# A change to a kernel

A Trainium2 kernel in raw Bass. Each change is traced through the code before it is run; then its result is given, and at the end why.

## The inputs

From the reference program:

~~~python
kernel_name = 'mk_perceiver_d1_seqx_r4_9c2898'
~~~

The reference program's inputs, by name, type and shape:

~~~text
x: float32 [16, 64, 1024]
ctx_4096: float32 [16, 1024, 1024]
L0_xattn_x1_scale: float32 [1]
L0_xattn_x1_zp: float32 [1]
L0_xattn_x2_scale: float32 [1]
L0_xattn_x2_zp: float32 [1]
L0_attn_Wqkv: float32 [1024, 1088]
L0_attn_Wo: float32 [1024, 1024]
L0_ffn_weight: float32 [1024, 1024]
L0_ffn_bias: float32 [1024]
L0_ffn_gate_w: float32 [8, 1024]
L0_ffn_in_channel_scale: float32 [8, 1024]
L0_ffn_out_channel_scale: float32 [8, 1024]
~~~

## The kernel

This version passes the check below. Parts that the changes do not touch are left out, as marked.

~~~python
from contextlib import ExitStack
import numpy as np
import concourse.bass as bass
from concourse import mybir
F32 = mybir.dt.float32
F16 = mybir.dt.float16
BF16 = mybir.dt.bfloat16
FP8 = mybir.dt.float8e4
I16 = mybir.dt.int16
I32 = mybir.dt.int32
ALU = mybir.AluOpType
ACT = mybir.ActivationFunctionType
AX = mybir.AxisListType
P = 128
B, S, H = 16, 64, 1024
TILES = B * S // P
NH, D = 32, 32
NQKV = NH * D + 2 * D
KT = H // P
E = 8
HALF = 512
EPS = 1e-5
NEG_INF = -1e30
SCALE = float(D) ** -0.5
C_W, C_LN, C_ATT, C_XS = 256.0, 1024.0, 16.0, 16.0
ITEMS = 8
RING = 4
UNITS = 66
def alibi_table():
    base = 2.0 ** (-2.0 ** (-(np.log2(NH) - 3)))
    slopes = (base ** np.arange(1, NH + 1, dtype=np.float64)).astype(np.float32)
    pos = np.arange(S, dtype=np.float32)
# ... lines 33 to 36 left out
class Step:
    T_ORDER = [("M", "PT00"), ("M", "PT01"), ("M", "PT10"), ("M", "PT11"), ("M", "Ta0"), ("M", "Ta1"),
               ("F", "T10"), ("F", "T11"), ("M", "T20"), ("M", "T21"), ("F", "Tk"), ("M", "rl"),
               ("F", "Tq0"), ("N", "T0"), ("F", "Tq1"), ("M", "rT"), ("M", "is0"), ("M", "is1")]
    def __init__(self, i, j, offset, used):
        self.i, self.j, self.offset, self.used = i, j, offset, used
        fixed = isinstance(i, int)
        self.next = not fixed or i + 1 < TILES
        self.front = not fixed or 0 <= i < TILES
        self.middle = not fixed or 1 <= i <= TILES
        self.back = not fixed or i >= 2
        has = {"N": self.next, "F": self.front, "M": self.middle}
        self.names = [n for r, n in self.T_ORDER if has[r]]
    def parity(self, ahead=0):
# ... lines 51 to 58 stand in the diff
        return (self.used[0] + self.names.index(name)) // 2 + self.used[1]
    def last_bank(self, back):
# ... lines 61 to 63 left out
def plain_step(i):
    n = 0
    for k in range(-1, i):
        has = {"N": k + 1 < TILES, "F": 0 <= k < TILES, "M": 1 <= k <= TILES}
        n += sum(has[r] for r, _ in Step.T_ORDER)
    return Step(i, 0, i, (n, 0))
def loop_step(j, offset):
    first, per = plain_step(1).used[0], len(Step.T_ORDER) // 2
    return Step(j * 2 + offset, j, offset, (first, (j * 2 + (offset - 1)) * per))
class Chain:
    def __init__(self, e, sem, per_round):
        self.e, self.sem, self.per_round = e, sem, per_round
        self.n, self.rounds = 0, 0
    def link(self, ins):
        ins.then_inc(self.sem, 1)
        self.n += 1
        self.e.wait_ge(self.sem, self.rounds + self.n)
def run_steps(e, first_half, second_half, chain=None):
    second_half(plain_step(-1))
    first_half(plain_step(0))
    second_half(plain_step(0))
    first_half(plain_step(1))
    rounds = (TILES - 2) // 2
    start = chain.n if chain else 0
    with e.Fori(0, rounds) as j:
        if chain:
            chain.rounds = j * chain.per_round
        for u in range(2):
            second_half(loop_step(j, 1 + u))
            first_half(loop_step(j, 2 + u))
        if chain:
            assert chain.n - start == chain.per_round, chain.n - start
    if chain:
        chain.n, chain.rounds = start + rounds * chain.per_round, 0
    for i in range(TILES - 1, TILES + 2):
        second_half(plain_step(i))
        if i < TILES + 1:
# ... lines 101 to 104 left out
def build(nc, x, context, s1_in, z1_in, s2_in, z2_in, wqkv, wo, w_t, bias, gate_t, in_scale,
          out_scale, alibi, part_mask, out):
    ctx = ExitStack()
    with ctx:
        def sb(name, shape, dt):
            return ctx.enter_context(nc.sbuf_tensor(name, shape, dt))
        def sem(name):
            return ctx.enter_context(nc.semaphore(name))
# ... lines 113 to 115 left out
        alibi_sb = sb("alibi_sb", [P, NH // 2 * S], F32)
        bias_sb = sb("bias_sb", [P, H], F32)
        gate_sb = sb("gate_sb", [P, KT, E], F32)
        insc = sb("insc", [4 * E, H], F16)
        outsc = sb("outsc", [4 * E, H], F16)
# ... lines 121 to 123 left out
        mask_sb = sb("mask_sb", [4 * E, 2], F32)
# ... lines 125 to 128 left out
        (qS1, qZ1, qS2, qZ2) = (quant[:, k:k + 1] for k in range(4))
        qpar = sb("qpar", [P, 10], F32)
        (qR1, qR2, qZi, qF, qZ2s, qS12, qC, qKf, qT1, qT2) = (qpar[:, k:k + 1] for k in range(10))
# ... lines 132 to 135 left out
        X = [sb(f"X{k}", [P, H], F32) for k in range(2)]
        X2 = sb("X2", [P, H], F32)
# ... lines 138 to 142 left out
        ln2T = sb("ln2T", [P, KT, P], F32)
        attT = [sb(f"attT_{p}", [P, KT, P], F16) for p in ("hi", "lo")]
# ... lines 145 to 148 left out
        Pr = sb("Pr", [P, 2, NH // 2 * S], F32)
        PT = [sb(f"PT_{p}", [P, 2, HALF], F16) for p in ("hi", "lo")]
        tok = sb("tok", [P, H], F32)
# ... lines 152 to 158 left out
        rs = sb("rs", [P, 4], F32)
        rstack = sb("rstack", [P, 4, E], F16)
        rT = sb("rT", [4 * E, P], F16)
        C = ctx.enter_context(nc.psum_tensor("C", [P, 2, HALF], F32))
        T = ctx.enter_context(nc.psum_tensor("T", [P, 2, HALF], F32))
# ... lines 164 to 169 stand in the diff
        s_out = sem("s_out")
        s_init = sem("s_init")
        s_prep = sem("s_prep")
        s_prepa = sem("s_prepa")
# ... lines 174 to 201 left out
        s_an = sem("s_an")
        s_Ta = sem("s_Ta")
        s_tahi = sem("s_tahi")
# ... lines 205 to 222 left out
        s_free = [sem(f"s_free{k}") for k in range(2)]
# ... lines 224 to 232 left out
        pieces = {0: [("qkv", k) for k in range(KT)],
                  1: [("wo", k) for k in range(KT // 2)] + [("ffn", k) for k in range(KT // 2)]}
        def uses(t, c):
            more = 0 if isinstance(t, int) and t == 0 else 2 if isinstance(t, int) and t == 1 else 4
            return t * 2 + (c // RING + more)
        def subtract_max(e, s, h, b):
            rows = Pr[:, b, h * HALF:(h + 1) * HALF].rearrange("p (g k) -> p g k", k=S)
# ... lines 240 to 245 stand in the diff
            def load_piece(slot, use, dst, src):
                at_least(e, s_rf[slot], use)
                e.dma_start(dst, src).then_inc(s_ld[slot], 16)
            e.dma_start(quant[:, 0:1], s1_in.rearrange("(o c) -> o c", o=1).broadcast_to([P, 1]))\
# ... lines 250 to 252 left out
            e.dma_start(quant[:, 2:3], s2_in.rearrange("(o c) -> o c", o=1).broadcast_to([P, 1]))\
                .then_inc(s_quant, 16)
            e.dma_start(quant[:, 3:4], z2_in.rearrange("(o c) -> o c", o=1).broadcast_to([P, 1]))\
                .then_inc(s_quant, 16)
# ... lines 257 to 276 stand in the diff
                            dst, src = ring[:, slot, 0:NQKV], wqkv_v[:, k, :]
                        else:
# ... lines 279 to 291 stand in the diff
                                     fill=1.0, base=0, pattern=[[-1, P]], channel_multiplier=1))
            for m in (*kbd, *vbd):
                link(e.memset(m[:, :, :], 0.0))
# ... lines 295 to 299 left out
            def inv_std(k, t, factor):
# ... lines 301 to 303 left out
                e.tensor_tensor(rstd[k][:, 2:3], rstd[k][:, 1:2], consts[:, factor:factor + 1],
                                ALU.mult).then_inc(s_rstd[k], 1)
            def first_half(s):
                if s.middle:
                    subtract_max(e, s, 0, 1)
                    subtract_max(e, s, 1, 1)
                for n in range(2):
                    if s.back:
                        cols = slice(n * HALF, (n + 1) * HALF)
                        e.wait_ge(s_fe, (s.i - 2) * 2 + n + 1)
                        if n == 0:
                            e.wait_ge(s_x2b, s.i - 1)
                        e.tensor_tensor(X2[:, cols], X2[:, cols], XL[:, cols], ALU.add).then_inc(s_y, 1)
            def second_half(s):
                if s.front:
# ... lines 319 to 329 stand in the diff
                    e.wait_ge(s_row, s.i + 2)
                    nx = X[s.parity(1)]
                    e.tensor_tensor(nx[:, :], nx[:, :], rowsum[:, 1:2].broadcast_to([P, H]), ALU.add)\
                        .then_inc(s_xc, 1)
            run_steps(e, first_half, second_half, chain)
        @block.scalar
        def _(e):
            def hi_part(dst, src, scale, done):
                e.activation(dst, src, ACT.Identity, scale=scale).then_inc(done, 1)
            def load_x(s):
                at_least(e, s_x2, s.i * 2)
                e.dma_start(X[s.parity(1)][:, :], x_v[bass.ds(s.i + 1, 1)].rearrange("o p h -> (o p) h"))\
                    .then_inc(s_x[s.parity(1)], 16)
            def conv(t, c):
                slot, use = c % RING, uses(t, c)
                e.wait_ge(s_ld[slot], (use + 1) * 16)
# ... lines 346 to 355 stand in the diff
                        dst, src, f, sc = Wqkv[0][:, k, :], ring[:, slot, 0:NQKV], ACT.Identity, C_W
                    else:
                        src = ring[:, slot, :].rearrange("p (k n) -> p k n", k=2)
                        dst = (Wo[0] if kind == "wo" else sgn)[:, 2 * k:2 * k + 2, :]
                        f, sc = (ACT.Identity, C_W) if kind == "wo" else (ACT.Sign, 1.0)
                    if kind == "ffn":
                        e.activation(dst, src, f, scale=sc, saturate=False).then_inc(s_rf[slot], 1)
                    else:
                        e.activation(dst, src, f, scale=sc).then_inc(s_whi, 1)
            def exp(s, h, b):
# ... lines 366 to 368 left out
                e.activation(Pr[:, b, cols], Pr[:, b, cols], ACT.Exp).then_inc(s_exp, 1)
# ... lines 370 to 378 left out
            def store(s):
                t = s.i - 2
                e.wait_ge(s_y, t * 2 + 2)
                e.dma_start(out_v[bass.ds(t, 1)].rearrange("o p h -> (o p) h"), X2[:, :])\
                    .then_inc(s_out, 16)
            def pt_hi(s, h, b):
                n = (s.i - 1) * 4 + 2 * h + b
# ... lines 386 to 397 stand in the diff
                if c == 0:
                    at_least(e, s_ffn, (s.i - 1) * 2)
                hi_part(T16[0][:, 4 * c:4 * c + 4, :].rearrange("p k t -> p (k t)"),
                        T[:, s.bank(f"T1{c}"), :], 1.0, s_t1hi)
# ... lines 402 to 406 left out
            def kv_copy(s):
                e.wait_ge(s_qkv, s.i * 3 + 1)
                at_least(e, s_Tq, s.i * 3)
                e.activation(q_sb[:, H:].rearrange("p (r d) -> p r d", r=4),
                             C[:, 0, 0:D].unsqueeze(1).broadcast_to([P, 4, D]), ACT.Identity,
                             scale=dq).then_inc(s_q, 1)
                at_least(e, s_pv, s.i * 4)
                for b in range(2):
                    for h in range(2):
                        last = e.activation(vbd[0][h * S:(h + 1) * S, b, h * D:(h + 1) * D],
                                            C[b * S:(b + 1) * S, 0, D:2 * D], ACT.Identity, scale=dq)
                last.then_inc(s_vhi, 1)
# ... lines 419 to 437 left out
            def t0_copy(s):
# ... lines 439 to 441 left out
                e.activation(aT[:, :, :].rearrange("p k t -> p (k t)"), T[:, bank, :].bitcast(BF16),
                             ACT.Identity).then_inc(s_free[bank], 1)
            def router_exp(s):
                m = s.i - 1
                e.wait_ge(s_nmx, m + 1)
                e.activation(rt[:, E:2 * E], rt[:, 0:E], ACT.Exp, bias=rs[:, 0:1]).then_inc(s_rexp, 1)
# ... lines 448 to 453 left out
            def xs_hi(s, c):
                m = s.i - 1
                e.wait_ge(s_xs, m * 2 + c + 1)
                if c == 0 and s.front:
                    e.wait_ge(s_qkv, s.i * 3 + 3)
# ... lines 459 to 469 stand in the diff
                    conv(s.i, 6)
                if b:
# ... lines 472 to 479 left out
                if f:
                    conv(s.i, 7)
# ... lines 482 to 516 stand in the diff
                    t2_copy(s, 0)
# ... lines 518 to 524 stand in the diff
                if f:
# ... lines 526 to 538 stand in the diff
            chain = Chain(e, s_dve, 2 * LINKS)
            link = chain.link
            def lo_part(dst, src, hi, scale, done):
                if scale == 1.0:
                    e.tensor_tensor(dst, src, hi, ALU.subtract).then_inc(done, 1)
                else:
# ... lines 545 to 558 stand in the diff
            link(e.tensor_tensor(qT1, qF, zfrac[:, 0, 0:1], ALU.subtract))
# ... lines 560 to 580 stand in the diff
                        hi, lo, src = Wqkv[0][:, k, :], Wqkv[1][:, k, :], ring[:, slot, 0:NQKV]
                    else:
                        hi, lo = (w[:, 2 * k:2 * k + 2, :] for w in Wo)
                        src = ring[:, slot, :].rearrange("p (k n) -> p k n", k=2)
                    lo_part(lo, src, hi, C_W, s_rf[slot])
            def stats(k, src, waits):
# ... lines 587 to 591 left out
            def norm(k, t, src, ins_done):
                e.wait_ge(s_rstd[k], t + 1)
# ... lines 594 to 600 stand in the diff
                else:
# ... lines 602 to 607 stand in the diff
                                accum_out=rowsum[:, 0:1]).then_inc(s_a, 1)
                e.wait_ge(s_a, t + 1)
                e.tensor_scalar(rowsum[:, 1:2], rowsum[:, 0:1], qKf, qC, ALU.add, ALU.mult)\
                    .then_inc(s_row, 1)
            def stats0(s):
                e.wait_ge(s_x[s.parity(1)], (s.pair(1) + 1) * 16)
                stats(0, X[s.parity(1)], lambda h: None)
            def clip(t, c):
                slot = c % RING
                e.wait_ge(s_rf[slot], uses(t, c) + 1)
                at_least(e, s_ctx, t * 4 + c // 2 - 1)
                e.tensor_scalar(b16[:, slot, :, :].rearrange("p k n -> p (k n)"), i16[:, c % 2, :],
                                -128.0, 127.0, ALU.max, ALU.min).then_inc(s_clip, 1)
            def x1(s):
                src = X[s.parity()]
                e.wait_ge(s_ctx, s.i * 4 + 4)
                e.wait_ge(s_xc, s.i + 1)
                e.scalar_tensor_tensor(src[:, :], C[:, :, :].rearrange("p a n -> p (a n)"), qS12,
                                       src[:, :], ALU.mult, ALU.add).then_inc(s_x1, 1)
# ... lines 627 to 638 left out
            def v_lo(s):
                e.wait_ge(s_vhi, s.i + 1)
                for b in range(2):
                    for h in range(2):
                        at = (slice(h * S, (h + 1) * S), b, slice(h * D, (h + 1) * D))
                        last = e.scalar_tensor_tensor(vbd[1][at], C[b * S:(b + 1) * S, 0, D:2 * D],
                                                      1.0 / (C_W * C_LN), vbd[0][at],
                                                      ALU.mult, ALU.subtract)
                last.then_inc(s_v, 1)
            def q_lo(s, c):
                e.wait_ge(s_qhi, s.i * 3 + (c + 1) % 3 + 1)
                if c < 2:
                    bank = s.bank(f"Tq{c}")
                    hi, lo = (t[:, :, 4 * c:4 * c + 4, :].rearrange("p b g t -> p g b t") for t in qT)
                    lo_part(lo, T[:, bank, :].rearrange("p (g b t) -> p g b t", b=2, t=S), hi, 1.0,
                            s_free[bank])
                else:
                    bank = s.bank("Tk")
                    for j in range(4):
                        at = (slice(32 * j, 32 * j + 32), slice(None), slice(S * j, S * j + S))
                        last = e.tensor_tensor(kbd[1][at], T[32 * j:32 * j + 32, bank, 0:P]
                                               .rearrange("p (b k) -> p b k", b=2), kbd[0][at],
                                               ALU.subtract)
# ... lines 662 to 667 stand in the diff
                                       ALU.mult, ALU.add).then_inc(s_stt, 1)
            def row_max(s, h, b):
                e.wait_ge(s_stt, (s.i - 1) * 4 + 2 * h + b + 1)
                e.tensor_reduce(mx[:, b, 8 * h:8 * h + 8], Pr[:, b, h * HALF:(h + 1) * HALF]
                                .rearrange("p (g k) -> p g k", k=S), AX.X, ALU.max).then_inc(s_mx, 1)
            def pt_lo(s, h, b):
                bank = s.bank(f"PT{h}{b}")
                e.wait_ge(s_pthi, (s.i - 1) * 4 + 2 * h + b + 1)
                lo_part(PT[1][:, b, :], T[:, bank, :], PT[0][:, b, :], 1.0, s_free[bank])
            def attn_rows(s, h, b):
                n = (s.i - 1) * 4 + 2 * h + b
                e.wait_ge(s_pv, n + 1)
                at_least(e, s_an, n)
                u = R[:, 2 * b + h, 0:4 * UNITS].rearrange("p (u w) -> p u w", w=UNITS)
                link(e.reciprocal(rcp[:, :, :], u[:, :, 2 * D:UNITS]))
                o = tok[:, (2 * b + h) * 256:(2 * b + h + 1) * 256]
                e.tensor_tensor(o.rearrange("p (u h d) -> p u h d", u=4, h=2),
# ... lines 685 to 696 stand in the diff
                e.wait_ge(s_wo, m * 2 + n + 1)
                at_least(e, s_out, m * 16)
                cols = slice(n * HALF, (n + 1) * HALF)
                e.scalar_tensor_tensor(X2[:, cols], R[:, n, :], 1.0 / (C_W * C_ATT), src[:, cols],
                                       ALU.mult, ALU.add).then_inc(s_x2, 1)
            def stats2(s):
                stats(2, X2, lambda h: e.wait_ge(s_x2, (s.i - 1) * 2 + h + 1))
            def norm2(s):
# ... lines 705 to 709 left out
                norm(2, m, X2, lambda ins: ins.then_inc(s_xl2, 1))
            def router_max(s):
                m, bank = s.i - 1, s.bank("rl")
                e.wait_ge(s_rl, m + 1)
                e.tensor_copy(rt[:, 0:E], T[:, bank, 0:E]).then_inc(s_free[bank], 1)
                e.wait_ge(s_free[bank], s.turn("rl") + 1)
                e.tensor_reduce(rs[:, 0:1], rt[:, 0:E], AX.X, ALU.max, negate=True).then_inc(s_nmx, 1)
# ... lines 717 to 737 left out
            def result(s, n):
# ... lines 739 to 742 left out
                e.scalar_tensor_tensor(XL[:, cols], R[:, 2 + n, :], 1.0 / C_XS, XL[:, cols],
                                       ALU.mult, ALU.mult).then_inc(s_fe, 1)
            def first_half(s):
                f, m, b = s.front, s.middle, s.back
                if m:
                    row_max(s, 0, 0)
                    subtract_max(e, s, 0, 0)
# ... lines 750 to 848 stand in the diff
                return bank
            def emptied(s, name):
                e.wait_ge(s_free[s.bank(name)], s.turn(name) + 1)
# ... lines 852 to 855 left out
            def t0(s):
# ... lines 857 to 859 left out
                for k in range(KT):
                    last = e.transpose(T[:, bank, :].bitcast(BF16)[:, k * P:(k + 1) * P],
                                       rows[:, k, :], ident_b[:, :])
                last.then_inc(s_T0, 1)
            def context(t, pair, s=None):
# ... lines 865 to 869 left out
                def products(k, lhs, first, last):
                    for n in range(2):
                        for b in range(2):
                            ins = e.matmul(C[b * S:(b + 1) * S, n, :], lhs(b),
# ... lines 874 to 884 left out
            def transposes(s, name, blocks, done):
                bank = bank_for(s, name)
                for n, src in enumerate(blocks):
                    last = e.transpose(T[:, bank, n * P:(n + 1) * P], src, ident[:, :])
                last.then_inc(done, 1)
            def t1(s):
                e.wait_ge(s_xl1, s.i + 1)
                for c in range(2):
# ... lines 893 to 913 stand in the diff
                if c < 2:
# ... lines 915 to 918 left out
            def scores(s, h, b):
# ... lines 920 to 925 left out
                for half in range(2):
                    pair = 2 * h + half
                    lhs = [t[:, b, 2 * pair:2 * pair + 2, :].rearrange("p g t -> p (g t)") for t in qT]
                    last = split_product(R[:, 2 * b + h, half * 256:(half + 1) * 256],
                                         lhs, [k[:, b, :] for k in kbd], True, True)
                last.then_inc(s_sc, 1)
# ... lines 932 to 939 left out
            def pv(s, h, b):
# ... lines 941 to 950 left out
                for n in range(4):
                    dst = R[:, 2 * b + h, n * UNITS:(n + 1) * UNITS]
# ... lines 953 to 970 stand in the diff
                if k == KT - 1:
                    last.then_inc(s_wo, 1)
# ... lines 973 to 978 left out
            def router(s):
# ... lines 980 to 982 left out
                for k in range(KT):
                    last = e.matmul(T[:, bank, 0:E], ln2T[:, k, :], gate_sb[:, k, :],
                                    start=k == 0, stop=k == KT - 1)
                last.then_inc(s_rl, 1)
# ... lines 987 to 992 left out
            def inscale(s, c):
                bank = bank_for(s, f"is{c}")
# ... lines 995 to 1001 stand in the diff
                                    start=True, stop=True)
                last.then_inc(s_is, 1)
            def outscale(s, n):
                bank = s.last_bank(1 - n)
                e.wait_ge(s_free[bank], s.turns_before(bank))
                if s.middle:
                    e.wait_ge(s_stt, (s.i - 1) * 4 + 2 + n)
                elif n == 0:
                    e.wait_ge(s_x2, TILES * 2)
                ins = e.matmul(R[:, n, :], rT[:, :], outsc[:, n * HALF:(n + 1) * HALF],
                               start=True, stop=True)
                if n == 1:
                    ins.then_inc(s_os, 1)
            def ffn(s, n, ks):
                for k in ks:
                    for part in range(2):
                        last = e.matmul(R[:, 2 + n, :], T16[part][:, k, :],
                                        sgn[:, k, n * HALF:(n + 1) * HALF],
# ... lines 1020 to 1026 stand in the diff
                    outscale(s, 0)
                    ffn(s, 0, low)
# ... lines 1029 to 1038 left out
                    pt(s, 1, 0)
                    pt(s, 1, 1)
# ... lines 1041 to 1080 stand in the diff
                if f:
                    tq(s, 1)
# ... lines 1083 to 1107 left out
    high = (np.arange(4 * E) // E % 2 == 0).astype(np.float32)
# ... lines 1109 to 1117 left out
~~~

## The check

Each version is built for the chip and then run in the instruction-level simulator with its race detector on. The run must end, and the outputs must be finite and agree with the reference within bounds. A version can fail by a data race, a semaphore race, a deadlock, NaN or inf, wrong values, a read of memory that it has not written, or a refusal by the build. The simulator fills memory that was never written with NaN and refuses most reads of bytes that still belong to an earlier tile. The race detector takes semaphore waits and drains, with what follows from them, as order. Queue order serves between TensorE's matmuls and transposes, except in the row-tile case below; on another engine it does not order a compute instruction's write after an earlier compute instruction's read, whatever the distance. It also counts as data races, when nothing orders them, two engines on one PSUM bank and 32-partition quadrant, reads included; two matmuls from different row tiles of one tiling mode into one bank and quadrant; and two Pool instructions in which different Q7 cores both read or both write the same 16 partitions, the cores being counted from each operand's start partition. A wait on an engine's compute instruction covers its earlier compute instructions. Most reads of SBUF or PSUM bytes last written under another tensor's name are refused, padding included.

## Change 1, to the kernel above

~~~diff
--- before.py
+++ after.py
@@ -51,8 +51,8 @@
         return (self.offset + ahead) % 2
     def pair(self, ahead=0):
         return self.j + (self.offset + ahead) // 2
-    def is_step(self, i):
-        return isinstance(self.i, int) and self.i == i
+    def is_step(self, *steps):
+        return isinstance(self.i, int) and self.i in steps
     def bank(self, name):
         return (self.used[0] + self.names.index(name)) % 2
     def turn(self, name):
@@ -164,6 +164,8 @@
         R = ctx.enter_context(nc.psum_tensor("R", [P, 4, HALF], F32))
         s_quant = sem("s_quant")
         s_const = sem("s_const")
+        s_bias = sem("s_bias")
+        s_warm = sem("s_warm")
         s_ld = [sem(f"s_ld{k}") for k in range(RING)]
         s_rf = [sem(f"s_rf{k}") for k in range(RING)]
         s_x = [sem(f"s_x{k}") for k in range(2)]
@@ -240,6 +242,10 @@
             e.wait_ge(s_mx, (s.i - 1) * 4 + 2 * h + b + 1)
             e.tensor_tensor(rows, rows, mx[:, b, 8 * h:8 * h + 8].unsqueeze(2).broadcast_to([P, 8, S]),
                             ALU.subtract).then_inc(s_sub[b], 1)
+        def attT_half(part, h):
+            return attT[part][:, 4 * h:4 * h + 4, :].rearrange("p g (b t) -> p b g t", b=2)
+        in_raw = X2[0:4 * E, :]
+        out_raw = ln2T[0:4 * E, :, :].rearrange("p k t -> p (k t)")
         block = ctx.enter_context(nc.Block())
         @block.sync
         def _(e):
@@ -257,20 +263,15 @@
             def first_half(s):
                 if not s.front:
                     return
+                if s.is_step(1):
+                    e.dma_start(bias_sb[:, :], bias.rearrange("(o n) -> o n", o=1)
+                                .broadcast_to([P, H])).then_inc(s_bias, 16)
                 for c in range(ITEMS):
                     pair, b = divmod(c, 2)
                     src = ctx_v[bass.ds(s.i * 2 + b, 1), :, pair * 2 * H:(pair + 1) * 2 * H]
                     load_piece(c % RING, uses(s.i, c), ring[:, c % RING, :],
                                src.rearrange("o p n -> (o p) n"))
-                if s.is_step(0):
-                    for dst, src in ((alibi_sb[:, :], alibi), (mask_sb[:, :], part_mask),
-                                     (bias_sb[:, :], bias.rearrange("(o n) -> o n", o=1).broadcast_to([P, H])),
-                                     (gate_sb[:, :, :], gate_t.rearrange("(k p) e -> p k e", p=P))):
-                        e.dma_start(dst, src).then_inc(s_const, 16)
-                    for k in range(4):
-                        e.dma_start(Pr[k * E:(k + 1) * E, 0, :], in_scale).then_inc(s_const, 16)
-                        e.dma_start(Pr[k * E:(k + 1) * E, 1, :], out_scale).then_inc(s_const, 16)
-                if any(s.is_step(i) for i in pieces):
+                if s.is_step(*pieces):
                     for n, (kind, k) in enumerate(pieces[s.i]):
                         slot = n % RING
                         if kind == "qkv":
@@ -279,13 +280,21 @@
                             dst = ring[:, slot, :].rearrange("p (k n) -> p k n", k=2)
                             src = (wo_v if kind == "wo" else wt_v)[:, 2 * k:2 * k + 2, :]
                         load_piece(slot, uses(s.i, ITEMS - 1) + 1 + n // RING, dst, src)
+                if s.is_step(0):
+                    for dst, src in ((alibi_sb[:, :], alibi), (mask_sb[:, :], part_mask),
+                                     (gate_sb[:, :, :], gate_t.rearrange("(k p) e -> p k e", p=P))):
+                        e.dma_start(dst, src).then_inc(s_const, 16)
+                    for dst, src in ((in_raw, in_scale), (out_raw, out_scale)):
+                        for k in range(4):
+                            e.dma_start(dst[k * E:(k + 1) * E, :], src).then_inc(s_const, 16)
             run_steps(e, first_half, lambda s: None)
             e.wait_ge(s_out, 16 * TILES)
-        ALL_CONST = 16 * (4 + 8)
+        ALL_CONST = 16 * (3 + 8)
         @block.gpsimd
         def _(e):
             chain = Chain(e, s_pool, 12)
             link = chain.link
+            e.memset(rs[:, 3:4], 0.0).then_inc(s_warm, 1)
             for m in (ident, ident_b, ident_h):
                 link(e.memset(m[:, :], 0.0))
                 link(e.affine_select(out=m[:, :], in_=m[:, :], compare_op=ALU.not_equal,
@@ -319,11 +328,11 @@
                     inv_std(1, s.i, 3)
                 if s.middle:
                     inv_std(2, s.i - 1, 2)
-                    if s.is_step(1):
-                        e.wait_ge(s_const, ALL_CONST)
                 if s.next:
                     inv_std(0, s.i + 1, 2)
                 if s.middle:
+                    if s.is_step(1):
+                        e.wait_ge(s_bias, 16)
                     e.wait_ge(s_xl2, s.i)
                     e.tensor_tensor(X2[:, :], X2[:, :], bias_sb[:, :], ALU.add).then_inc(s_x2b, 1)
                 if s.next:
@@ -346,10 +355,10 @@
                 at_least(e, s_clip, t * ITEMS + c - 1)
                 e.activation(i16[:, c % 2, :], ring[:, slot, :], ACT.Identity, scale=qR2,
                              bias=qZ2s).then_inc(s_rf[slot], 1)
-            def weights(s, wanted):
+            def weights(s, wanted, first=0, count=KT):
                 for n, (kind, k) in enumerate(pieces[s.i]):
                     slot = n % RING
-                    if kind != wanted:
+                    if kind != wanted or not first <= k < first + count:
                         continue
                     e.wait_ge(s_ld[slot], (uses(s.i, ITEMS - 1) + 2 + n // RING) * 16)
                     if kind == "qkv":
@@ -386,12 +395,12 @@
                 e.wait_ge(s_PT, n + 1)
                 at_least(e, s_pv, n - 1)
                 hi_part(PT[0][:, b, :], T[:, s.bank(f"PT{h}{b}"), :], 1.0, s_pthi)
-            def ta_hi(s, b):
+            def ta_hi(s, h):
                 m = s.i - 1
-                e.wait_ge(s_Ta, m * 2 + b + 1)
+                e.wait_ge(s_Ta, m * 2 + h + 1)
                 at_least(e, s_wo, m * 2)
-                e.activation(attT[0][:, :, b * S:(b + 1) * S],
-                             T[:, s.bank(f"Ta{b}"), :].rearrange("p (g t) -> p g t", t=S),
+                e.activation(attT_half(0, h), T[:, s.bank(f"Ta{h}"), :]
+                             .rearrange("p (b g t) -> p b g t", b=2, t=S),
                              ACT.Identity, scale=C_ATT).then_inc(s_tahi, 1)
             def t1_hi(s, c):
                 e.wait_ge(s_T1, s.i * 2 + c + 1)
@@ -459,11 +468,14 @@
                 if c == 0 and not s.front:
                     e.wait_ge(s_ffn, m * 2)
                 hi_part(T16[0][:, 4 * c:4 * c + 4, :], ln2T[:, 4 * c:4 * c + 4, :], 1.0, s_xshi)
-            e.wait_ge(s_prep, 1)
             def prepare_scales():
                 e.wait_ge(s_const, ALL_CONST)
-                e.activation(insc[:, :], Pr[0:4 * E, 0, :], ACT.Identity).then_inc(s_prepa, 1)
-                e.activation(outsc[:, :], Pr[0:4 * E, 1, :], ACT.Identity).then_inc(s_prepa, 1)
+                e.activation(insc[:, :], in_raw, ACT.Identity).then_inc(s_prepa, 1)
+                e.activation(outsc[:, :], out_raw, ACT.Identity).then_inc(s_prepa, 1)
+            e.wait_ge(s_warm, 1)
+            e.activation(rs[:, 2:3], rs[:, 3:4], ACT.Identity)
+            load_x(plain_step(-1))
+            e.wait_ge(s_prep, 1)
             def first_half(s):
                 f, m, b = s.front, s.middle, s.back
                 if f:
@@ -482,35 +494,39 @@
                 if m:
                     pt_hi(s, 1, 0)
                     pt_hi(s, 1, 1)
-                if s.is_step(0):
-                    prepare_scales()
-                    weights(s, "qkv")
-                if s.is_step(1):
-                    weights(s, "wo")
                 if m:
                     ta_hi(s, 0)
                     ta_hi(s, 1)
                 if b:
                     store(s)
                 if s.is_step(1):
-                    weights(s, "ffn")
+                    weights(s, "wo")
             def second_half(s):
                 f, m, n = s.front, s.middle, s.next
-                if n:
+                late = s.is_step(0, 1)
+                early = n and not late
+                if early:
                     conv(s.i + 1, 0)
                     conv(s.i + 1, 1)
-                    if f:
-                        conv(s.i + 1, 2)
+                    conv(s.i + 1, 2)
+                if s.is_step(0):
+                    load_x(s)
+                    weights(s, "qkv", 0, KT // 2)
                 if f:
                     t1_hi(s, 0)
                     t1_hi(s, 1)
+                if s.is_step(0):
+                    weights(s, "qkv", KT // 2)
+                if f:
                     kv_copy(s)
-                if n:
+                if n and not s.is_step(-1, 0):
                     load_x(s)
-                    if not f:
-                        conv(s.i + 1, 2)
+                if s.is_step(1):
+                    weights(s, "ffn")
+                if early:
                     conv(s.i + 1, 3)
-                    conv(s.i + 1, 4)
+                    if f:
+                        conv(s.i + 1, 4)
                 if f:
                     q_copy(s, 0)
                 if m:
@@ -518,7 +534,7 @@
                     t2_copy(s, 1)
                 if f:
                     q_hi(s, 2)
-                if n:
+                if early and f:
                     conv(s.i + 1, 5)
                 if m:
                     router_exp(s)
@@ -526,13 +542,29 @@
                     q_hi(s, 0)
                 if n:
                     t0_copy(s)
+                if s.is_step(-1):
+                    conv(s.i + 1, 4)
+                    conv(s.i + 1, 5)
                 if f:
                     q_copy(s, 1)
+                if late:
+                    conv(s.i + 1, 0)
+                    conv(s.i + 1, 1)
+                if f:
                     q_hi(s, 1)
+                if s.is_step(0):
+                    prepare_scales()
                 if m:
                     rt_copy(s)
+                if late:
+                    conv(s.i + 1, 2)
+                if m:
                     xs_hi(s, 0)
                     xs_hi(s, 1)
+                if late:
+                    conv(s.i + 1, 3)
+                    conv(s.i + 1, 4)
+                    conv(s.i + 1, 5)
             run_steps(e, first_half, second_half)
         @block.vector
         def _(e):
@@ -545,14 +577,15 @@
                     e.scalar_tensor_tensor(dst, src, scale, hi, ALU.mult, ALU.subtract)\
                         .then_inc(done, 1)
             e.wait_ge(s_quant, 4 * 16)
+            link(e.reciprocal(qR2, qS2))
+            link(e.tensor_scalar(qZ2s, qZ2, -128.0, None, ALU.add))
+            e.tensor_tensor(qS12, qS1, qS2, ALU.mult).then_inc(s_prep, 1)
+            e.wait_ge(s_prep, 1)
             link(e.reciprocal(qR1, qS1))
-            link(e.reciprocal(qR2, qS2))
             link(e.tensor_scalar(zi32[:, :], qZ1, 0.0, 255.0, ALU.max, ALU.min))
             link(e.tensor_copy(qZi, zi32[:, :]))
             link(e.tensor_tensor(qF, qZi, qZ1, ALU.subtract))
             link(e.tensor_scalar(zflag[:, :], qF, 0.0, None, ALU.not_equal))
-            link(e.tensor_scalar(qZ2s, qZ2, -128.0, None, ALU.add))
-            link(e.tensor_tensor(qS12, qS1, qS2, ALU.mult))
             link(e.scalar_tensor_tensor(qC, qZ2s, -1.0, qS12, ALU.mult, ALU.mult))
             link(e.tensor_scalar(qKf, qF, float(H), None, ALU.mult))
             link(e.tensor_copy(zfrac[:, 0, :], qF.broadcast_to([P, S])))
@@ -560,21 +593,19 @@
             link(e.tensor_copy(zfrac[:, 1, :], qT1.broadcast_to([P, S])))
             link(e.tensor_tensor(qT2, qT1, zfrac[:, 1, 0:1], ALU.subtract))
             e.tensor_copy(zfrac[:, 2, :], qT2.broadcast_to([P, S])).then_inc(s_prep, 1)
-            e.wait_ge(s_prep, 1)
+            e.wait_ge(s_prep, 2)
             def prepare_scales():
-                for k, sc in enumerate((insc, outsc)):
+                for k, (raw, sc) in enumerate(((in_raw, insc), (out_raw, outsc))):
                     e.wait_ge(s_prepa, k + 1)
-                    link(e.tensor_tensor(Pr[0:4 * E, k, :], Pr[0:4 * E, k, :], sc[:, :], ALU.subtract))
-                    link(e.tensor_scalar(Pr[0:4 * E, k, :], Pr[0:4 * E, k, :], mask_sb[:, 1:2], None,
-                                         ALU.mult))
-                    ins = e.scalar_tensor_tensor(sc[:, :], sc[:, :], mask_sb[:, 0:1],
-                                                 Pr[0:4 * E, k, :], ALU.mult, ALU.add)
+                    link(e.tensor_tensor(raw, raw, sc[:, :], ALU.subtract))
+                    link(e.tensor_scalar(raw, raw, mask_sb[:, 1:2], None, ALU.mult))
+                    ins = e.scalar_tensor_tensor(sc[:, :], sc[:, :], mask_sb[:, 0:1], raw,
+                                                 ALU.mult, ALU.add)
                     ins.then_inc(s_prep, 1)
-                e.wait_ge(s_prep, 3)
-            def weights(s):
+            def weights(s, first=0, count=KT):
                 for n, (kind, k) in enumerate(pieces[s.i]):
                     slot = n % RING
-                    if kind == "ffn":
+                    if kind == "ffn" or not first <= k < first + count:
                         continue
                     e.wait_ge(s_whi, {0: 0, 1: KT}[s.i] + n + 1)
                     if kind == "qkv":
@@ -594,7 +625,7 @@
                 ins = e.tensor_scalar(XL[:, :], src[:, :], mv[k][:, 0:1], rstd[k][:, 2:3],
                                       ALU.subtract, ALU.mult)
                 ins_done(ins)
-            def norm0(s):
+            def norm0(s, between=lambda: None):
                 src, t = X[s.parity(1)], s.i + 1
                 if s.middle:
                     e.wait_ge(s_T2, s.i * 2)
@@ -602,6 +633,7 @@
                     at_least(e, s_T1, s.i * 2 + 2)
                 norm(0, t, src, link)
                 link(e.tensor_scalar(aq[:, :], XL[:, :], qR1, qZ1, ALU.mult, ALU.add))
+                between()
                 link(e.tensor_scalar(aq[:, :], aq[:, :], 0.0, 255.0, ALU.max, ALU.min))
                 at_least(e, s_T0, t)
                 e.tensor_scalar(a16[:, :], aq[:, :], qZi, None, ALU.subtract, ALU.add,
@@ -662,6 +694,8 @@
                     last.then_inc(s_free[bank], 1)
             def scores_in(t, h, b):
                 e.wait_ge(s_sc, t * 4 + 2 * h + b + 1)
+                if isinstance(t, int) and t == 0:
+                    e.wait_ge(s_const, ALL_CONST)
                 at_least(e, s_PT, t * 4)
                 cols = slice(h * HALF, (h + 1) * HALF)
                 e.scalar_tensor_tensor(Pr[:, b, cols], R[:, 2 * b + h, :], SCALE, alibi_sb[:, cols],
@@ -685,12 +719,15 @@
                                 u[:, :, 0:2 * D].rearrange("p u (h d) -> p u h d", h=2),
                                 rcp[:, :, :].unsqueeze(3).broadcast_to([P, 4, 2, D]),
                                 ALU.mult).then_inc(s_an, 1)
-            def ta_lo(s, b):
-                bank = s.bank(f"Ta{b}")
-                e.wait_ge(s_tahi, (s.i - 1) * 2 + b + 1)
-                lo_part(attT[1][:, :, b * S:(b + 1) * S],
-                        T[:, bank, :].rearrange("p (g t) -> p g t", t=S),
-                        attT[0][:, :, b * S:(b + 1) * S], C_ATT, s_free[bank])
+            def ta_lo(s, h):
+                bank = s.bank(f"Ta{h}")
+                e.wait_ge(s_tahi, (s.i - 1) * 2 + h + 1)
+                for b in range(2):
+                    last = e.scalar_tensor_tensor(
+                        attT_half(1, h)[:, b, :, :],
+                        T[:, bank, b * 256:(b + 1) * 256].rearrange("p (g t) -> p g t", t=S),
+                        C_ATT, attT_half(0, h)[:, b, :, :], ALU.mult, ALU.subtract)
+                last.then_inc(s_free[bank], 1)
             def x2(s, n):
                 m = s.i - 1
                 src = X[s.parity(-1)]
@@ -750,99 +787,115 @@
                     row_max(s, 0, 1)
                     scores_in(s.i - 1, 1, 1)
                     row_max(s, 1, 0)
+                    pt_lo(s, 0, 0)
+                    pt_lo(s, 0, 1)
                     subtract_max(e, s, 1, 0)
                     row_max(s, 1, 1)
-                if f:
-                    clip(s.i, 5)
-                if m:
-                    pt_lo(s, 0, 0)
-                    pt_lo(s, 0, 1)
                 if b:
                     result(s, 0)
                 if m:
                     attn_rows(s, 0, 0)
                     attn_rows(s, 0, 1)
                 if f:
-                    clip(s.i, 6)
+                    clip(s.i, 5)
                 if m:
                     pt_lo(s, 1, 0)
                     pt_lo(s, 1, 1)
+                    ta_lo(s, 0)
                 if b:
                     result(s, 1)
+                if f:
+                    clip(s.i, 6)
+                    clip(s.i, 7)
                 if m:
                     attn_rows(s, 1, 0)
-                if s.is_step(0):
-                    clip(s.i, 7)
-                    prepare_scales()
-                    weights(s)
-                if s.is_step(1):
                     attn_rows(s, 1, 1)
-                    clip(s.i, 7)
-                    weights(s)
-                    ta_lo(s, 0)
-                    ta_lo(s, 1)
-                elif m:
-                    ta_lo(s, 0)
-                    attn_rows(s, 1, 1)
-                    if f:
-                        clip(s.i, 7)
-                    ta_lo(s, 1)
             def second_half(s):
                 f, m, n = s.front, s.middle, s.next
-                if n:
+                late = s.is_step(0, 1)
+                early = n and not late
+                if s.is_step(-1):
+                    stats0(s)
+                    norm0(s)
+                if early:
                     clip(s.i + 1, 0)
                 if f:
                     x1(s)
-                if n:
+                if m:
+                    ta_lo(s, 1)
+                if s.is_step(0):
+                    weights(s, 0, 2)
+                if early:
                     clip(s.i + 1, 1)
                 if f:
                     norm1(s)
+                if s.is_step(0):
+                    weights(s, 2, 2)
+                if s.is_step(1):
+                    weights(s)
                 if m:
                     x2(s, 0)
                 if f:
                     t1_lo(s, 0)
                     t1_lo(s, 1)
+                if s.is_step(0):
+                    weights(s, 4, 4)
                 if m:
                     x2(s, 1)
                     stats2(s)
                 if f:
                     v_lo(s)
-                if n:
+                if early:
                     clip(s.i + 1, 2)
                 if m:
                     norm2(s)
-                if n:
+                if n and not s.is_step(-1):
                     stats0(s)
+                if early:
                     clip(s.i + 1, 3)
-                if n:
-                    norm0(s)
-                if f:
+                if n and not s.is_step(-1):
+                    norm0(s, lambda: q_lo(s, 2))
+                elif f:
                     q_lo(s, 2)
                 if m:
                     router_max(s)
                     router_probs(s)
                 if f:
                     q_lo(s, 0)
-                if n:
+                if late:
+                    clip(s.i + 1, 0)
+                    clip(s.i + 1, 1)
+                if early:
                     clip(s.i + 1, 4)
                 if f:
                     q_lo(s, 1)
                     scores_in(s.i, 0, 0)
                     scores_in(s.i, 0, 1)
+                if s.is_step(0):
+                    prepare_scales()
+                if late:
+                    clip(s.i + 1, 2)
                 if m:
                     xs(s, 0)
                     xs(s, 1)
                     xs_lo(s, 0)
                     xs_lo(s, 1)
+                if late:
+                    clip(s.i + 1, 3)
                 if f:
                     scores_in(s.i, 1, 0)
+                if late:
+                    clip(s.i + 1, 4)
             run_steps(e, first_half, second_half, chain)
         @block.tensor
         def _(e):
             e.wait_ge(s_init, 1)
-            e.wait_ge(s_prep, 1)
+            e.wait_ge(s_prep, 2)
             uneven = e.alloc_register("uneven")
             e.reg_load(uneven, zflag[0:1, 0:1])
+            low, high = range(KT // 2), range(KT // 2, KT)
+            def k_low(ks):
+                return ks[0] == 0
             def bank_for(s, name):
                 bank = s.bank(name)
                 at_least(e, s_free[bank], s.turn(name))
@@ -893,21 +946,20 @@
                     transposes(s, f"T1{c}", [XL[:, k * P:(k + 1) * P] for k in range(4 * c, 4 * c + 4)],
                                s_T1)
             def qkv(s, n, ks=range(KT)):
-                if n == 2:
+                if n == 2 and k_low(ks):
                     emptied(s, "T10")
                     emptied(s, "T11")
                     e.wait_ge(s_x1, s.i + 1)
-                    if s.is_step(0):
-                        for slot in range(RING):
-                            e.wait_ge(s_rf[slot], 4)
-                if n == 0:
+                if n == 0 and k_low(ks):
                     at_least(e, s_an, s.i * 4)
                 dst = (R[:, 2, :], R[:, 3, :], C[:, 0, 0:2 * D])[n]
                 cols = slice(n * HALF, min((n + 1) * HALF, NQKV))
                 for k in ks:
+                    if s.is_step(0) and n == 2:
+                        e.wait_ge(s_rf[k % RING], 3 + k // RING)
                     last = split_product(dst, [t[:, k, :] for t in T16], [w[:, k, cols] for w in Wqkv],
                                          k == 0, k == KT - 1)
-                if k == KT - 1:
+                if ks[-1] == KT - 1:
                     last.then_inc(s_qkv, 1)
             def tq(s, c):
                 e.wait_ge(s_q, s.i * 3 + (c + 1) % 3 + 1)
@@ -953,18 +1005,20 @@
                     lhs = [p[:, b, n * P:(n + 1) * P] for p in PT]
                     last = split_product(dst, lhs, [v[:, b, :] for v in vbd], True, True)
                 last.then_inc(s_pv, 1)
-            def ta(s, b):
-                e.wait_ge(s_an, (s.i - 1) * 4 + b + 3)
-                transposes(s, f"Ta{b}", [tok[:, b * HALF + n * P:b * HALF + (n + 1) * P]
-                                         for n in range(4)], s_Ta)
-            def project(s, n, ks=range(KT)):
-                if n == 0:
+            def ta(s, h):
+                e.wait_ge(s_an, (s.i - 1) * 4 + 2 * h + 2)
+                transposes(s, f"Ta{h}", [tok[:, b * HALF + n * P:b * HALF + (n + 1) * P]
+                                         for b in range(2) for n in (2 * h, 2 * h + 1)], s_Ta)
+            def project(s, n, ks):
+                if k_low(ks) and n == 0:
                     emptied(s, "Ta0")
+                if k_low(ks) and n == 1:
+                    e.wait_ge(s_an, (s.i - 1) * 4 + 3)
+                if not k_low(ks) and n == 0:
                     emptied(s, "Ta1")
-                    if s.is_step(1):
-                        for slot in range(RING):
-                            e.wait_ge(s_rf[slot], 7)
                 for k in ks:
+                    if s.is_step(1) and n == 0:
+                        e.wait_ge(s_rf[k // 2], 7)
                     last = split_product(R[:, n, :], [t[:, k, :] for t in attT],
                                          [w[:, k, n * HALF:(n + 1) * HALF] for w in Wo],
                                          k == 0, k == KT - 1)
@@ -995,7 +1049,7 @@
                 if c == 0:
                     emptied(s, "rT")
                     if s.is_step(1):
-                        e.wait_ge(s_prep, 3)
+                        e.wait_ge(s_prep, 4)
                 for k in range(4):
                     at = (4 * c + k) * P
                     last = e.matmul(T[:, bank, k * P:(k + 1) * P], insc[:, at:at + P], rT[:, :],
@@ -1020,7 +1074,6 @@
                                         start=k == 0 and part == 0, stop=k == KT - 1 and part == 1)
                 if k == KT - 1:
                     last.then_inc(s_ffn, 1)
-            low, high = range(KT // 2), range(KT // 2, KT)
             def first_half(s):
                 f, m, b = s.front, s.middle, s.back
                 if b:
@@ -1041,40 +1094,49 @@
                 if b:
                     ffn(s, 1, high)
                 if m:
+                    ta(s, 0)
                     pv(s, 1, 0)
-                    ta(s, 0)
+                if f:
+                    context(s.i, 2)
+                if m:
                     pv(s, 1, 1)
                 if f:
-                    context(s.i, 2)
-                if m:
+                    context(s.i, 3)
+                if m:
+                    project(s, 0, low)
                     ta(s, 1)
-                if f:
-                    context(s.i, 3)
-                if m:
-                    project(s, 0)
                     project(s, 1, low)
+                    project(s, 0, high)
             def second_half(s):
                 f, m, n = s.front, s.middle, s.next
                 if f:
                     t1(s)
                 if m:
                     project(s, 1, high)
-                if f:
+                if s.is_step(0):
+                    for k in range(KT):
+                        for c in (2, 0, 1):
+                            qkv(s, c, [k])
+                elif f:
                     qkv(s, 2)
                     qkv(s, 0)
                 if m:
                     t2(s)
                 if f:
-                    qkv(s, 1, low)
+                    if not s.is_step(0):
+                        qkv(s, 1, low[:1])
                     tq(s, 2)
+                    if not s.is_step(0):
+                        qkv(s, 1, low[1:])
                 if m:
                     router(s)
                 if f:
                     tq(s, 0)
+                if f and not s.is_step(0):
                     qkv(s, 1, high[:1])
                 if n:
                     t0(s)
-                if f:
+                if f and not s.is_step(0):
                     qkv(s, 1, high[1:])
                 if n:
                     context(s.i + 1, 0, s)
~~~

### Trace

1. Hunks in order.
 - `is_step(*steps)` takes several step numbers.
 - New semaphores: `s_bias`, `s_warm`.
 - New names: `attT_half`, `in_raw` (X2, partitions 0-31), `out_raw` (ln2T, partitions 0-31).
 - Sync: the bias load moves to step 1 with its own semaphore. Constants load after the step 0 weight pieces, and `ALL_CONST` becomes 16*11.
 - Pool: a memset of `rs[:, 3:4]` and a bias wait under `is_step(1)`.
 - Scalar: `weights` takes a range, `ta_hi` goes by head half, the raw scales move, a warm-up activation is added, and `load_x`, `conv` and `weights` are reordered.
 - Vector: `s_prep` is split in two, `weights` takes a range, `norm0` gets `between`, `ta_lo` makes two writes, and both halves are reordered.
 - Tensor: `qkv` is interleaved in step 0, `ta` and `project` are split by half, and there are new waits on `s_rf`.

2. Which steps carry an integer `i`? TILES is 16*64/128 = 8. `run_steps` issues second_half(-1), first_half(0), second_half(0) and first_half(1) as plain steps. Then `Fori(0, 3)` issues `second_half(loop_step(j, 1 + u))` and `first_half(loop_step(j, 2 + u))`. Steps 1 to 6 of the second half and 2 to 7 of the first half therefore have `i = j*2+offset`, a register expression. `is_step` demands `isinstance(self.i, int)`. So `is_step(1)` is true in first_half(1) and false in every second half.

3. Constants. Three plain loads plus two times four raw loads make 11, which equals `16 * (3 + 8)`. `in_raw` is a [32, 1024] view and `out_raw` flattens 8*128 = 1024, matching `insc`/`outsc` [32, H]. Is X2 overwritten too early? `x2` is first issued in the second half of step 1, on Vector. The k=0 `scalar_tensor_tensor` read of `in_raw` precedes the k=1 links, whose waits on `s_dve` cover it. ln2T is next written by Scalar's `t2_copy`, after `x2`, `norm2` and PE's `t2`, so it follows a wait on a later Vector instruction. These accesses close.

4. `s_prep` goes 1 (qS12), 2 (zfrac), 3 and 4 (scales). Scalar waits for 1, and qR2 and qZ2s are linked before that increment. PE waits for 2 before `reg_load` of `zflag`. `inscale` asks for 4, but only under `is_step(1)`. The numbers agree.

5. Warm-up: Pool writes `rs[:, 3:4]`, Scalar waits `s_warm` 1 and writes `rs[:, 2:3]`. The column is written before it is read, and rs is four columns wide. A later Vector use in the unseen router lines would follow a Scalar semaphore such as `s_rexp`. `load_x(plain_step(-1))` writes X[0] and counts `s_x[0]`; second_half skips -1 and 0, and step 0 issues its own `load_x` into X[1]. No load is lost or doubled.

6. Step 0 weights. Each slot has 2 context conversions, so `s_rf` = 2. The qkv pieces add one increment per `lo_part`: piece k leaves `s_rf[k % 4]` at 3 + k//4, exactly PE's wait `3 + k // RING`. Scalar converts 0-3, then `t1_hi`, then 4-7. Vector's `weights(s, 0, 2)`, `(2, 2)` and `(4, 4)` follow in the same order. The load of piece 4 needs `s_rf[0]` = 3, given by piece 0. PE's three interleaved groups lie in R bank 2, R bank 3 and C bank 0, so one group's start flag does not clear another's bits (the Trainium skill's PSUM page: the zero region is one bank). At k = 7 the increments of `s_qkv` come in order 2, 0, 1, as before. Step 0 runs through.

7. Late conversions. In second_half(0) Scalar does conv(1, 0..5). conv(1, 2) needs `s_clip` 9 (8 + 2 - 1), given by clip(1, 0), which Vector issues after `q_lo(s, 0)`. conv(1, 5) needs 12, given by clip(1, 3). Both are issued. First_half(1) brings conv 6 and 7 and clips 5 to 7. After step 1's eight items each `s_rf[slot]` is 4 + 2 = 6.

8. Now first_half(1) on PE, where `is_step(1)` is true. Order at the end: `ta(s, 0)`, `pv(s, 1, 0)`, `context(2)`, `pv(s, 1, 1)`, `context(3)`, `project(s, 0, low)`, `ta(s, 1)`. In `project`, for k = 0: `if s.is_step(1) and n == 0: e.wait_ge(s_rf[k // 2], 7)`. So `s_rf[0]` must reach 7 before PE gets to `ta(s, 1)`. Who gives the seventh increment? Slot 0's next piece is ("wo", 0), and its increment is Vector's `lo_part(lo, src, hi, C_W, s_rf[slot])` in `weights`, after `e.wait_ge(s_whi, KT + n + 1)` = 9.

9. Who gives `s_whi` 9? Scalar's `weights(s, "wo")` in first_half(1). It now stands after `ta_hi(s, 0)` and `ta_hi(s, 1)`. `ta_hi(s, 1)` has `e.wait_ge(s_Ta, m * 2 + h + 1)` = 2 with m = 0. The second `s_Ta` comes from PE's `ta(s, 1)`, which stands after the blocked `project(s, 0, low)`. That is a ring: PE waits for Vector's Wo low part, which needs Scalar's Wo high part, which waits behind `ta_hi(s, 1)` for PE's second transpose. Can the old order have avoided this? Yes: there `project(s, 0)` came after both `ta` calls, and `weights(s, "wo")` came before `ta_hi`.

10. Does some other instruction raise `s_rf[0]` to 7? A context conversion of step 2 needs a load with use uses(2, 0) = 8, so `s_rf[0]` at least 8 first. The ffn piece in slot 0 is loaded only at `s_rf[0]` >= 7. Neither can come first. The ring stands.

11. The Vector side breaks separately. `if s.is_step(1): weights(s)` now sits in second_half, where by step 2 it is never true, so the Wo low parts are never issued at all. Scalar's `weights(s, "ffn")` in second_half is dropped likewise, so `sgn` is not filled. Vector enters the loop at clip(2, 0), which needs `s_rf[0]` 9, and stops. Sync stops on the ffn piece in slot 0, needing 7.

12. Remaining places. Pool's `if s.is_step(1): e.wait_ge(s_bias, 16)` is also in a second half and never emitted, so the read of `bias_sb` would have no wait on its DMA. That read waits for `s_xl2` of tile 0, which needs `x2`, hence `project`; it is never reached. `ta_lo` and `ta_hi` with `attT_half` have matching shapes: hi [P, 2, 4, 64] against a 512-column bank, lo [P, 4, 64] per b. The Vector chain inside the loop gains no link, so its build assertion is not disturbed.

13. Weighing: steps -1 and 0 show no earlier fault in the printed lines. In first_half of step 1 PE stops at `s_rf[0]` >= 7 on every schedule, by two independent causes (the ring of steps 8-9 and the missing Vector call of step 11). The missing `s_bias` wait lies behind that stop. The forecast is a deadlock.

Verdict before the run: it deadlocks (chance of passing: 2 in 100).

### Result

The version deadlocked.

~~~text
DeadlockException: Deadlock detected!
simulate(): machine quiescent with 35 timeline(s) still parked — deadlock:
  core 0 I-121: parked on SemWait { wait: SyncWait { sync_type: semaphore, id: 108, ant_name: Some("s_rf0"), wait_mode: sem_ge_imm, wait_value: Some(7), wait_reg: None }, receive_overhead_ns: 0 }
  core 0 I-2539: parked on SemWait { wait: SyncWait { sync_type: semaphore, id: 108, ant_name: Some("s_rf0"), wait_mode: sem_ge_imm, wait_value: Some(7), wait_reg: None }, receive_overhead_ns: 29 }
  core 0 I-332: parked on SemWait { wait: SyncWait { sync_type: semaphore, id: 123, ant_name: Some("s_st1"), wait_mode: sem_ge_reg, wait_value: None, wait_reg: Some("Pool_tmp_329") }, receive_overhead_ns: 35 }
  core 0 I-4232: parked on SemWait { wait: SyncWait { sync_type: semaphore, id: 108, ant_name: So
~~~

## Trying a fix

Steps 8, 9 and 11 found it: I-121 and I-2539 park on `s_rf0` >= 7, the missing first Wo low part; the message is cut after I-4232. Both Wo conversions must precede the half 1 copies, inside plain `first_half(1)`; the `sgn` conversion and step 12's bias wait move there too.

~~~diff
--- before.py
+++ after.py
@@ -317,4 +317,6 @@
                     subtract_max(e, s, 0, 1)
                     subtract_max(e, s, 1, 1)
+                if s.is_step(1):
+                    e.wait_ge(s_bias, 16)
                 for n in range(2):
                     if s.back:
@@ -332,6 +334,4 @@
                     inv_std(0, s.i + 1, 2)
                 if s.middle:
-                    if s.is_step(1):
-                        e.wait_ge(s_bias, 16)
                     e.wait_ge(s_xl2, s.i)
                     e.tensor_tensor(X2[:, :], X2[:, :], bias_sb[:, :], ALU.add).then_inc(s_x2b, 1)
@@ -495,4 +495,6 @@
                     pt_hi(s, 1, 0)
                     pt_hi(s, 1, 1)
+                if s.is_step(1):
+                    weights(s, "wo")
                 if m:
                     ta_hi(s, 0)
@@ -501,5 +503,5 @@
                     store(s)
                 if s.is_step(1):
-                    weights(s, "wo")
+                    weights(s, "ffn")
             def second_half(s):
                 f, m, n = s.front, s.middle, s.next
@@ -522,6 +524,4 @@
                 if n and not s.is_step(-1, 0):
                     load_x(s)
-                if s.is_step(1):
-                    weights(s, "ffn")
                 if early:
                     conv(s.i + 1, 3)
@@ -811,4 +811,6 @@
                     attn_rows(s, 1, 0)
                     attn_rows(s, 1, 1)
+                if s.is_step(1):
+                    weights(s)
             def second_half(s):
                 f, m, n = s.front, s.middle, s.next
@@ -832,6 +834,4 @@
                 if s.is_step(0):
                     weights(s, 2, 2)
-                if s.is_step(1):
-                    weights(s)
                 if m:
                     x2(s, 0)
~~~

Scalar's Wo high parts need only loads admitted at `s_rf` 6, and Vector's low parts then give 7 before `ta_lo(s, 1)`, so PE reaches `ta(s, 1)`. The ffn pieces give 8, which admits tile 2. No chain link is added. The loop and tail have not run with the new order; a race or ring through left-out waits is the remaining risk, though the printed orders close. Chance of passing: 77 in 100.

The patched version passed the check.

The pass confirms that the wait for 7 on `s_rf0` is now met and the run ends; it did not run on a chip, and no hunk was tested alone. The patch cures the fault. "Both Wo conversions must precede the half 1 copies" is too wide: `project(s, 0, low)` needs only pieces 0 and 1. Given up is the change's later `sgn` conversion. Tile 2's conversions keep the `early` order, as they did in the failing change: the 1 in `is_step(0, 1)` still never matches in a second half.

## Why change 1 failed

The deciding rule is that a wait must have a signaller that is emitted and does not itself stand behind that wait. It comes from the code; the hang page of the Trainium skill lists unsatisfiable semaphore waits as a cause of hangs, so a chip would hang too (not run). Before the change, `weights(s, "wo")` preceded `ta_hi`, and Vector's `weights(s)` stood in `first_half`, where step 1 is plain.

The trace in hindsight. The forecast was right, by the true cause. Steps 8 and 9 decided it, with step 2 supplying the fact about register step numbers and step 11 the missing Vector call. The result settles that step 0 does not block; Pool's parked register wait on `s_st1` agrees with Pool having entered the loop. Step 12's missing `s_bias` wait lies behind the stop, at a read which the failing run never reached; the patched version puts that wait in Pool's plain `first_half(1)`. Step 3's remark on `t2_copy` and step 5's on later router lines rested on left-out lines.

To carry over. When code guarded by a fixed step number moves between halves of a peeled loop, check that the new half is issued for that step with an integer index. When a producer is moved behind a wait, follow that wait to see whether its signaller stands behind the consumer.
